# A change to a kernel

A Trainium2 kernel in raw Bass. Each change is traced through the code before it is run; then its result is given, and at the end why.

## The inputs

From the reference program:

~~~python
kernel_name = 'mk_gps_d2_gnn_r8_033a6d'
~~~

The reference program's inputs, by name, type and shape:

~~~text
x: float32 [6250, 256]
src: int32 [200000]
dst: int32 [200000]
edge_weight: float32 [200000]
L0_gnn_W: float32 [256, 256]
L0_mix_wq: float32 [256, 256]
L0_mix_bq: float32 [256]
L0_mix_wk: float32 [256, 256]
L0_mix_bk: float32 [256]
L0_mix_wv: float32 [256, 256]
L0_mix_bv: float32 [256]
L0_mix_wo: float32 [256, 256]
L0_mix_bo: float32 [256]
L0_ffn_router_w: float32 [8, 256]
L0_ffn_w1: float32 [8, 256, 256]
L0_ffn_b1: float32 [8, 256]
L0_ffn_w2: float32 [8, 256, 256]
L0_ffn_b2: float32 [8, 256]
L1_gnn_W: float32 [256, 256]
L1_gnn_b: float32 [256]
L1_gnn_W1: float32 [256, 256]
L1_gnn_b1: float32 [256]
L1_gnn_W2: float32 [256, 256]
L1_gnn_b2: float32 [256]
L1_mix_w_qkv: float32 [256, 768]
L1_mix_b_qkv: float32 [768]
L1_mix_norm_g: float32 [256]
L1_mix_norm_b: float32 [256]
L1_mix_w_fc1: float32 [256, 768]
L1_mix_b_fc1: float32 [768]
L1_mix_w_fc2: float32 [768, 256]
L1_mix_b_fc2: float32 [256]
L1_ffn_router_w1: float32 [256, 128]
L1_ffn_router_b1: float32 [128]
L1_ffn_router_w2: float32 [128, 6]
L1_ffn_router_b2: float32 [6]
L1_ffn_expert_w1: float32 [6, 256, 256]
L1_ffn_expert_b1: float32 [6, 256]
L1_ffn_expert_w2: float32 [6, 256, 256]
L1_ffn_expert_b2: float32 [6, 256]
L1_ffn_expert_w3: float32 [6, 256, 256]
L1_ffn_expert_b3: float32 [6, 256]
~~~

## The kernel

This version passes the check below. Parts that the changes do not touch are left out, as marked.

~~~python
from contextlib import ExitStack
import numpy as np
import concourse.bass as bass
from concourse import mybir
F32, I32, U32 = mybir.dt.float32, mybir.dt.int32, mybir.dt.uint32
ALU = mybir.AluOpType
ACT = mybir.ActivationFunctionType
AX = mybir.AxisListType
P = 128
N, D, E = 6250, 256, 200000
T = 125
NT = N // T
G = NT // 2
GN = 2 * T
KD = D // P
EC = -(-E // P)
TAIL = E - (P - 1) * EC
HALF = 8
CHUNKS = -(-((P * EC + NT * (P - 1)) // P) // (2 * HALF)) * 2 * HALF
RING = 2 * HALF
BANKS = 4
FIRST = 9 * 32
SC = 16
MAGIC = 1.5 * 2.0 ** 23
EPS = 1e-5
E0, E1 = 8, 6
KC = (P - 1 + CHUNKS) // P
class Chain:
    def __init__(self, engine, sem):
        self.engine, self.sem, self.base, self.n = engine, sem, 0, 0
    def begin(self, index, steps):
        self.start, self.steps = self.base + self.n, steps
        self.base, self.n = index * steps + self.start, 0
    def end(self, trips):
        assert self.n == self.steps, (self.n, self.steps)
        self.base, self.n = self.start + trips * self.steps, 0
    def did(self, instruction):
        instruction.then_inc(self.sem, 1)
        self.n += 1
    def settle(self):
        self.engine.wait_ge(self.sem, self.base + self.n)
    def settle_apart(self):
        self.settle()
        self.apart()
    def apart(self):
        self.engine.sem_inc(self.spare, 1)
    def link(self, instruction):
        self.did(instruction)
        self.settle()
def apart(nc, m):
    nc.gpsimd.sem_inc(m.pool_spare, 1)
def tile_of(view, t, width):
    return view[0:T, bass.ds(t, 1), 0:width].rearrange("p a b -> p (a b)")
class Memory:
    def __init__(self, nc, ctx):
        def sb(name, shape, dt=F32):
            return ctx.enter_context(nc.sbuf_tensor(name, shape, dt))
        self.x = sb("x_res", [P, NT, D + 1])
        self.acc = sb("acc", [P, NT, D])
        self.flat = self.acc[:, :, :].rearrange("p a b -> p (a b)")
        parts = (RING * (D + 1), RING * T, CHUNKS, 2 * (CHUNKS + HALF))
        self.region = sb("gather_region", [P, sum(parts)])
        at = [sum(parts[:n]) for n in range(5)]
        rows, hot, dst, lew = (self.region[:, at[n]:at[n + 1]] for n in range(4))
        self.rows = rows.rearrange("p (s d) -> p s d", s=RING)
        self.hot = hot.rearrange("p (s n) -> p s n", s=RING)
        self.dst = dst.bitcast(I32)
        self.lew = lew.rearrange("p (c f) -> p c f", f=2)
        self.blk = sb("chunk_tile", [1, KC * P], I32)
        self.idx = sb("idx_stage", [P, 2, HALF], I32)
        self.w = sb("weights", [P, 12, KD, D])
        self.ident = sb("ident", [P, P])
        self.iota = sb("iota_free", [P, P])
        self.iota_i = sb("iota_int", [P, P], I32)
        self.row_bias = sb("row_bias", [P, 7, D])
        self.col_bias = sb("col_bias", [P, 48])
        self.mean = sb("mean", [P, NT])
        self.rstd = sb("rstd", [P, NT])
        self.dinv = sb("dinv", [P, NT])
        self.stats = sb("stats", [P, 2, 6])
        self.mv = sb("mean_var", [P, 2, 2])
        self.work = sb("work", [P, 22, D])
        self.small = sb("small", [P, 256])
        self.chain = Chain(nc.vector, ctx.enter_context(nc.semaphore("vector_done")))
        self.pool_spare = ctx.enter_context(nc.semaphore("pool_waited"))
        self.chain.spare = ctx.enter_context(nc.semaphore("vector_waited"))
        self.row_in = [ctx.enter_context(nc.semaphore(f"row_in_{s}")) for s in range(RING)]
        self.ps = ctx.enter_context(nc.psum_tensor("ps", [P, 8, 512], F32))
        self.table = [nc.dram_tensor(f"table{n}", (N, D), F32, kind="Internal").ap() for n in range(2)]
        self.sorted = nc.dram_tensor("sorted_edges", (P * CHUNKS, 2), F32, kind="Internal").ap()
        self.chunk_dram = nc.dram_tensor("chunk_tile_dram", (P * KC,), I32, kind="Internal").ap()
COL = {"bq": 0, "gnn_b": 2, "gnn_b1": 4, "bq1": 6, "norm_g": 8, "norm_b": 10, "fc1": 12,
       "router_b1": 18, "expert": 20}
ROW = {"bk": 0, "bv": 1, "bo": 2, "bk1": 3, "bv1": 4, "fc2": 5, "gnn_b2": 6}
def norm_stats(nc, dve, chain, m):
# ... lines 96 to 108 left out
    inverse_root(nc, chain, m.rstd[0:T, :], var[0:T, :], EPS, m.small[0:T, 64:64 + NT], m.small[0:T, 128:128 + NT])
def inverse_root(nc, chain, out, value, add, half, guess):
    chain.link(nc.vector.tensor_scalar(half, value, add, None, ALU.add))
    chain.link(nc.vector.tensor_scalar(guess.bitcast(I32), half.bitcast(I32), 1, None, ALU.arith_shift_right))
    chain.link(nc.vector.tensor_scalar(out.bitcast(I32), guess.bitcast(I32), -1.0, float(0x5F3759DF), ALU.mult, ALU.add))
    chain.link(nc.vector.tensor_scalar(half, half, -0.5, None, ALU.mult))
    for _ in range(3):
        chain.link(nc.vector.tensor_tensor(guess, out, out, ALU.mult))
        chain.link(nc.vector.tensor_tensor(guess, guess, half, ALU.mult))
        chain.link(nc.vector.scalar_tensor_tensor(out, guess, 1.5, out, ALU.add, ALU.mult))
def group_stats(nc, chain, m, tiles, root):
    chain.apart()
    for k in range(2):
        chain.did(nc.vector.bn_stats(m.stats[0:T, k, :], tiles[k]))
    chain.settle_apart()
    for k in range(2):
        chain.did(nc.vector.bn_aggr(m.mv[0:T, k, :], m.stats[0:T, k, :]))
    chain.settle()
    inverse_root(nc, chain, root, m.mv[0:T, :, 1], EPS, m.small[0:T, 10:12], m.small[0:T, 12:14])
STATS_STEPS = 2 + 2 + 13
def normalise(nc, m, out, g, k):
    t = g * 2 + k
    return nc.vector.tensor_scalar(out, tile_of(m.x, t, D), m.mean[0:T, bass.ds(t, 1)], m.rstd[0:T, bass.ds(t, 1)],
                                   ALU.subtract, ALU.mult)
def transpose_group(nc, m, bank, tiles):
    for h in range(KD):
        for k in range(2):
            last = nc.tensor.transpose(m.ps[:, bank, h * GN + k * T:h * GN + (k + 1) * T],
                                       tiles[0:T, k, h * P:(h + 1) * P], m.ident[0:T, 0:T])
    return last
def rows_times(nc, out, xT, w, start=True, stop=True):
    for h in range(KD):
        last = nc.tensor.matmul(out, xT(h), w(h), start=start and h == 0, stop=stop and h == KD - 1)
    return last
def edges_and_mix0(nc, m, sem, a):
    src_i, dst_i, ew, blk, loc, mask, scan, pos = (m.flat[:, n * EC:(n + 1) * EC] for n in range(8))
# ... lines 145 to 148 left out
    small = m.small
    cnt, base, start, tri = small[:, 0:NT], small[:, NT:2 * NT], small[:, 2 * NT:3 * NT], m.rows[:, 0, 0:P]
# ... lines 151 to 158 left out
    X_LOADS = 5 + 5 + 7 + 8
    x_dram = a["x"].rearrange("(t p) d -> p t d", p=T)
    W = m.work
# ... lines 162 to 171 left out
    ps = m.ps
# ... lines 173 to 181 left out
    bq = [m.col_bias[:, COL["bq"] + h:COL["bq"] + h + 1] for h in range(2)]
    def scatter(pool, first, h, count, stage_count):
        nc.gpsimd.tensor_copy(st_addr[:, h, 0:count], addr[:, bass.ds(first, count)]).then_inc(staged, 1)
        nc.gpsimd.tensor_copy(st_rec[:, h, 0:count, :].rearrange("p c f -> p (c f)"),
                              rec[:, bass.ds(first * 2, 2 * count)]).then_inc(staged, 1)
        pool.wait_ge(staged, stage_count)
        apart(nc, m)
        for j in range(count):
            nc.gpsimd.indirect_dma_start(
                out=m.sorted, out_offset=bass.IndirectOffsetOnAxis(ap=st_addr[:, h, j:j + 1], axis=0),
                in_=st_rec[:, h, j, :], in_offset=None).then_inc(scattered[h], 16)
    with nc.Block() as block:
        @block.sync
        def _(sp):
            sp.wait_ge(pads_set, 3)
            for src, to in ((a["src"], src_i), (a["dst"], dst_i), (a["edge_weight"], ew)):
                for lo, hi in ((0, 112), (112, P - 1)):
                    sp.dma_start(to[lo:hi, :], src[lo * EC:hi * EC].rearrange("(p c) -> p c", c=EC)).then_inc(edges_in, 16)
                sp.dma_start(to[P - 1:P, 0:TAIL], src[(P - 1) * EC:E].rearrange("(p c) -> p c", c=TAIL)).then_inc(edges_in, 16)
            sp.wait_ge(zeroed, 1)
            sp.dma_start(m.sorted.rearrange("(p c) f -> p (c f)", p=P), zeros[:, 0:2 * CHUNKS]).then_inc(sorted_zero, 16)
# ... lines 203 to 218 left out
            sp.wait_ge(of_out, 16)
            sp.dma_start(m.blk[:, :], m.chunk_dram.rearrange("(a c) -> a c", a=1)).then_inc(of_in, 16)
            sp.wait_ge(of_in, 16)
            to = m.table[0].rearrange("(t p) d -> p t d", p=T)
            with sp.Fori(0, G) as g:
                sp.wait_ge(table_ready, g + 1)
                sp.dma_start(to[:, bass.ds(g * 2, 2), :], table_sb[0:T, :, :]).then_inc(table_out, 16)
            sp.wait_ge(table_out, 16 * G)
        @block.gpsimd
        def _(pool):
            nc.gpsimd.iota(m.iota_i[:, :], [[1, P]], base=0, channel_multiplier=0).then_inc(made, 1)
            nc.gpsimd.memset(m.ident[:, :], 0.0).then_inc(made, 1)
            nc.gpsimd.memset(ones, 1.0).then_inc(made, 1)
            nc.gpsimd.memset(m.x[:, :, D:D + 1], 0.0).then_inc(made, 1)
            nc.gpsimd.iota(of_i, [[1, KC]], base=0, channel_multiplier=KC).then_inc(made, 1)
            pool.wait_ge(made, 5)
            nc.gpsimd.tensor_copy(m.iota[:, :], m.iota_i[:, :]).then_inc(made, 1)
            nc.gpsimd.tensor_copy(at, of_i).then_inc(made, 1)
            nc.gpsimd.affine_select(out=m.ident[:, :], in_=m.ident[:, :], compare_op=ALU.not_equal, fill=1.0,
                                    base=0, pattern=[[-1, P]], channel_multiplier=1).then_inc(made, 1)
            nc.gpsimd.affine_select(out=tri, in_=ones, compare_op=ALU.is_ge, fill=0.0,
                                    base=-1, pattern=[[1, P]], channel_multiplier=-1).then_inc(made, 1)
            nc.gpsimd.memset(zeros, 0.0).then_inc(zeroed, 1)
            pool.wait_ge(sorted_zero, 16)
            pool.wait_ge(placed, 1)
            trips, first = EC // (2 * SC), FIRST // (2 * SC)
            for lo, hi in ((0, first), (first, trips)):
                if lo:
                    pool.wait_ge(placed, 2)
                with pool.Fori(lo, hi) as i:
                    for h in range(2):
                        pool.wait_ge(scattered[h], i * (16 * SC))
                        scatter(pool, i * (2 * SC) + h * SC, h, SC, i * 4 + 2 * (h + 1))
            left = EC - trips * 2 * SC
            for h in range(2):
                count = min(SC, left - h * SC)
                if count > 0:
                    pool.wait_ge(scattered[h], trips * 16 * SC)
                    scatter(pool, trips * 2 * SC + h * SC, h, count, trips * 4 + 2 * (h + 1))
            pool.wait_ge(scattered[0], 16 * (trips * SC + min(SC, left)))
            pool.wait_ge(scattered[1], 16 * (trips * SC + max(0, left - SC)))
        @block.vector
        def _(dve):
# ... lines 262 to 272 left out
            with dve.Fori(0, NT) as b:
# ... lines 274 to 276 left out
                chain.end(NT)
            nc.vector.memset(small[:, 5 * NT:5 * NT + 1], 0.0).then_inc(counted, 1)
            dve.wait_ge(totalled, 1)
            chain.link(nc.vector.tensor_scalar(chunks, m.ps[:, 1, 0:NT], 1.0 / P, (P - 1.0) / P - 0.5 + 0.5 / P, ALU.mult, ALU.add))
# ... lines 281 to 344 left out
            for h in range(2):
                nc.vector.tensor_tensor(kvd[:, h, :], ps[:, 4, 129 * h:129 * h + P], same, ALU.mult).then_inc(kvd_ready, 1)
                nc.vector.tensor_scalar(ksd[:, h, :], same, ps[:, 4, 129 * h + P:129 * h + P + 1], None, ALU.mult).then_inc(kvd_ready, 1)
            with dve.Fori(0, G) as g:
                chain.begin(g, 5)
# ... lines 350 to 364 left out
                dve.wait_ge(y_done, g)
                nc.vector.tensor_tensor(oT, ps[:, 5, 0:2 * GN].rearrange("p (h c) -> p h c", h=2), rn, ALU.mult).then_inc(oT_ready, 1)
                xg = m.x[0:T, bass.ds(g * 2, 2), 0:D]
                dve.wait_ge(y_done, g + 1)
                chain.link(nc.vector.tensor_tensor(xg, xg, ps[0:T, 7, :].rearrange("p (k d) -> p k d", k=2), ALU.add))
                nc.vector.tensor_tensor(xg, xg, m.row_bias[0:T, ROW["bo"], :].unsqueeze(1).to_broadcast([T, 2, D]), ALU.add).then_inc(y_added, 1)
                chain.end(G)
        @block.scalar
        def _(act):
            with act.Fori(0, G) as g:
                act.wait_ge(tp_done, g + 1)
                act.wait_ge(proj, g * 3)
                nc.scalar.copy(xT, ps[:, 0, 0:2 * GN].rearrange("p (h c) -> p h c", h=2)).then_inc(xT_ready, 1)
                act.wait_ge(proj, g * 3 + 1)
                act.wait_ge(table_out, g * 16)
                nc.scalar.copy(table_sb[0:T, :, :], ps[0:T, 1, :].rearrange("p (k d) -> p k d", k=2)).then_inc(table_ready, 1)
                act.wait_ge(km_ready, g + 1)
                nc.scalar.activation(ke[0:T, :, :], kf[0:T, :, :], ACT.Exp).then_inc(ke_ready, 1)
            act.wait_ge(table_out, 16 * G)
            with act.Fori(0, G) as g:
                act.wait_ge(qtp, g + 1)
                act.wait_ge(q_done, g)
                nc.scalar.copy(xT, ps[:, 0, 0:2 * GN].rearrange("p (h c) -> p h c", h=2)).then_inc(qxT, 1)
                act.wait_ge(qm_ready, g * 2 + 2)
                nc.scalar.activation(qe, qm, ACT.Exp).then_inc(qe_ready, 1)
        @block.tensor
        def _(pe):
            pe.wait_ge(made, 9)
            pe.wait_ge(counted, 1)
            nc.tensor.matmul(m.ps[:, 0, 0:NT], tri, cnt, start=True, stop=True)
            nc.tensor.matmul(m.ps[:, 1, 0:NT], ones, cnt, start=True, stop=True).then_inc(totalled, 1)
            pe.wait_ge(x_in, 16 * X_LOADS)
            pe.wait_ge(set_up, 1)
# ... lines 398 to 445 left out
def mix1(nc, m, sem):
    W, ps = m.work, m.ps
    xn, xT, k_sb, v_sb = W[:, 0:2, :], W[:, 2:4, 0:GN], W[:, 4:6, :], W[:, 6:8, :]
    qT, x2, ln, hT = W[:, 4:6, 0:GN], W[:, 6:8, :], W[:, 8:10, :], W[:, 10:12, 0:GN]
    h1 = W[:, 12:18, 0:GN]
    logit, prob = W[:, 18, 0:P].rearrange("p (h e) -> p h e", h=2), W[:, 18, P:2 * P].rearrange("p (h e) -> p h e", h=2)
    diag, attnT = W[:, 19, :].rearrange("p (h e) -> p h e", h=2), W[:, 20, :].rearrange("p (h e) -> p h e", h=2)
# ... lines 453 to 456 left out
    col = lambda name, h: m.col_bias[:, COL[name] + h:COL[name] + h + 1]
    both = lambda bank: ps[0:T, bank, :].rearrange("p (k d) -> p k d", k=2)
    halves = lambda bank: ps[:, bank, 0:2 * GN].rearrange("p (h c) -> p h c", h=2)
    row = lambda name: m.row_bias[0:T, ROW[name], :].unsqueeze(1).to_broadcast([T, 2, D])
    second = G * RING
    last_chunks = second + G * 3 * RING
    def vector(dve, half):
        chain = m.chain
        nc.vector.memset(zero, 0.0).then_inc(s["set"], 1)
        nc.vector.memset(diag, 0.0).then_inc(s["set"], 1)
        with dve.Fori(0, G) as g:
            dve.wait_ge(s["tp"], g)
            for k in range(2):
                normalise(nc, m, xn[0:T, k, :], g, k).then_inc(s["xn"], 1)
            half(g * RING, 0)
            for bank, to, name in ((3, k_sb, "k"), (5, v_sb, "v")):
                dve.wait_ge(s["kv"], g)
                dve.wait_ge(s[name], g + 1)
                nc.vector.tensor_tensor(to[0:T, :, :], both(bank), row(name[0] == "k" and "bk1" or "bv1"), ALU.add).then_inc(s[name + "_sb"], 1)
            half(g * RING, 1)
        dve.wait_ge(s["kv"], G)
        for h in range(2):
            for b in range(2):
                chain.did(nc.vector.tensor_copy(logit[64 * b:64 * b + 64, h, :],
                                                ps[64 * b:64 * b + 64, 4, h * P + 64 * b:h * P + 64 * b + 64]))
        chain.settle()
        chain.link(nc.vector.tensor_reduce(mx, logit, AX.X, ALU.max))
        nc.vector.tensor_tensor(logit, logit, mx.unsqueeze(2).to_broadcast([P, 2, 64]), ALU.subtract).then_inc(s["logits"], 1)
        dve.wait_ge(s["exp"], 1)
        chain.link(nc.vector.tensor_reduce(sm, prob, AX.X, ALU.add))
        chain.link(nc.vector.reciprocal(sm, sm))
        dve.wait_ge(s["set"], 2)
        for h in range(2):
            for b in range(2):
                lo, hi = 64 * b, 64 * b + 64
                nc.vector.tensor_scalar(diag[lo:hi, h, lo:hi], prob[lo:hi, h, :], sm[lo:hi, h:h + 1], None, ALU.mult).then_inc(s["attn"], 1)
        with dve.Fori(0, G) as g:
            chain.begin(g, 1 + STATS_STEPS + 3)
# ... lines 495 to 503 left out
            group_stats(nc, chain, m, [x2[0:T, k, :] for k in range(2)], rs)
            dve.wait_ge(s["ln_tp"], g)
            for k in range(2):
                nc.vector.tensor_scalar(ln[0:T, k, :], x2[0:T, k, :], m.mv[0:T, k, 0:1], rs[:, k:k + 1],
                                        ALU.subtract, ALU.mult).then_inc(s["ln"], 1)
            xg = m.x[0:T, bass.ds(g * 2, 2), 0:D]
            dve.wait_ge(s["ln"], 2 * g + 2)
            chain.link(nc.vector.tensor_tensor(x2[0:T, :, :], x2[0:T, :, :], row("fc2"), ALU.add))
            chain.link(nc.vector.tensor_tensor(xg, xg, x2[0:T, :, :], ALU.add))
            for n in (1, 2, 3):
                half(base, n)
            dve.wait_ge(s["fc2"], g + 1)
            chain.link(nc.vector.tensor_tensor(xg, xg, both(7), ALU.add))
            nc.vector.memset(m.small[0:1, 20:21], 0.0).then_inc(s["x2"], 1)
            half(base, 4)
            half(base, 5)
            chain.end(G)
        half(last_chunks, 0)
        half(last_chunks, 1)
    def scalar(act):
        with act.Fori(0, G) as g:
            act.wait_ge(s["tp"], g + 1)
            act.wait_ge(s["v"], g)
            nc.scalar.copy(xT, halves(2)).then_inc(s["xT"], 1)
        act.wait_ge(s["logits"], 1)
        nc.scalar.activation(prob, logit, ACT.Exp, scale=64.0 ** -0.5).then_inc(s["exp"], 1)
        act.wait_ge(s["attn_tp"], 1)
        nc.scalar.copy(attnT, ps[:, 7, 0:2 * P].rearrange("p (h e) -> p h e", h=2)).then_inc(s["attnT"], 1)
        with act.Fori(0, G) as g:
            act.wait_ge(s["btp"], g + 1)
            act.wait_ge(s["q"], g)
            nc.scalar.copy(xT, halves(2)).then_inc(s["bxT"], 1)
            act.wait_ge(s["q"], g + 1)
            act.wait_ge(s["xf"], g)
            for h in range(2):
                nc.scalar.activation(qT[:, h, :], halves(3)[:, h, :], ACT.Identity, bias=col("bq1", h)).then_inc(s["qT"], 1)
            act.wait_ge(s["ln_tp"], g + 1)
            act.wait_ge(s["fc1"], 3 * g)
            for h in range(2):
                nc.scalar.activation(hT[:, h, :], halves(2)[:, h, :], ACT.Identity, bias=col("norm_b", h),
                                     scale=col("norm_g", h)).then_inc(s["hT"], 1)
            act.wait_ge(s["fc2"], g)
            for o in range(6):
                act.wait_ge(s["fc1"], 3 * g + o // 2 + 1)
                nc.scalar.activation(h1[:, o, :], halves(4 + o // 2)[:, o % 2, :], ACT.Gelu, bias=col("fc1", o)).then_inc(s["h1"], 1)
    def tensor(pe, products):
        pe.wait_ge(s["set"], 2)
        nc.tensor.matmul(ps[:, 4, 0:D], zero[:, 0:P], zero, start=True, stop=False, skip_group_check=True)
        with pe.Fori(0, G) as g:
            pe.wait_ge(s["xn"], g * 2 + 2)
            pe.wait_ge(s["xT"], g)
            transpose_group(nc, m, 2, xn).then_inc(s["tp"], 1)
            products(g * RING, 0, 0, 4)
            pe.wait_ge(s["xT"], g + 1)
            for n, bank, name in ((1, 3, "k"), (2, 5, "v")):
                pe.wait_ge(s[name + "_sb"], g)
                for k in range(2):
                    last = rows_times(nc, ps[0:T, bank, k * D:(k + 1) * D], lambda h: xT[:, h, k * T:(k + 1) * T],
                                      lambda h: m.w[:, 3 + n, h, :])
                last.then_inc(s[name], 1)
            products(g * RING, 0, 4, 8)
            products(g * RING, 1, 0, 2)
            pe.wait_ge(s["k_sb"], g + 1)
            pe.wait_ge(s["v_sb"], g + 1)
            for k in range(2):
                for h in range(2):
                    last = nc.tensor.matmul(ps[:, 4, h * P:(h + 1) * P], k_sb[0:T, k, h * P:(h + 1) * P],
                                            v_sb[0:T, k, h * P:(h + 1) * P], start=False, stop=False, skip_group_check=True)
            last.then_inc(s["kv"], 1)
            products(g * RING, 1, 2, 8)
        pe.wait_ge(s["attn"], 4)
        for h in range(2):
            last = nc.tensor.transpose(ps[:, 7, h * P:(h + 1) * P], diag[:, h, :], m.ident[:, :])
        last.then_inc(s["attn_tp"], 1)
        pe.wait_ge(s["attnT"], 1)
        with pe.Fori(0, G) as g:
            pe.wait_ge(s["bxn"], g * 2 + 2)
            pe.wait_ge(s["hT"], 2 * g)
            base = g * (3 * RING) + second
            transpose_group(nc, m, 2, xn).then_inc(s["btp"], 1)
            products(base, 0, 0, 4)
            pe.wait_ge(s["bxT"], g + 1)
            pe.wait_ge(s["x2"], g)
            for o in range(2):
                for h in range(2):
# ... lines 589 to 593 left out
            for k in range(2):
                for h in range(2):
                    last = nc.tensor.matmul(ps[0:T, 3, k * D + h * P:k * D + (h + 1) * P], qT[:, h, k * T:(k + 1) * T],
                                            attnT[:, h, :], start=True, stop=True)
            last.then_inc(s["xf"], 1)
            products(base, 1)
            pe.wait_ge(s["ln"], 2 * g + 2)
            transpose_group(nc, m, 2, ln).then_inc(s["ln_tp"], 1)
            products(base, 2, 0, 4)
            pe.wait_ge(s["hT"], 2 * g + 2)
            for o in range(6):
                if o % 2 == 0:
                    pe.wait_ge(s["h1"], 6 * g)
                for h in range(2):
                    last = nc.tensor.matmul(halves(4 + o // 2)[:, o % 2, :], m.w[:, 6 + o // 2, h, (o % 2) * P:(o % 2 + 1) * P],
                                            hT[:, h, :], start=h == 0, stop=h == 1)
                if o % 2:
                    last.then_inc(s["fc1"], 1)
                if o == 1:
                    products(base, 2, 4, 8)
            products(base, 3)
            pe.wait_ge(s["h1"], 6 * g + 6)
            pe.wait_ge(s["x2"], g)
            for k in range(2):
                for c in range(6):
                    last = nc.tensor.matmul(ps[0:T, 7, k * D:(k + 1) * D], h1[:, c, k * T:(k + 1) * T],
                                            m.w[:, 9 + c // 2, c % 2, :], start=c == 0, stop=c == 5)
            last.then_inc(s["fc2"], 1)
            products(base, 4)
            products(base, 5)
        products(last_chunks, 0)
        products(last_chunks, 1)
    return {"vector": vector, "scalar": scalar, "tensor": tensor}
def gather_sums(nc, m, sem, a, layer):
    width = D + 1 if layer == 0 else D
    into = m.x if layer == 0 else m.acc
    banks = 4 if layer == 0 else 2
    raw = m.flat[:, 2 * E0 * 2 * D:2 * E0 * 2 * D + 2 * CHUNKS]
    raw_v = raw.rearrange("p (c f) -> p c f", f=2)
    spare = m.work[:, :, :].rearrange("p a b -> p (a b)")
    vi, lo = spare[:, 0:CHUNKS].bitcast(I32), spare[:, CHUNKS:2 * CHUNKS].bitcast(I32)
    loaded, decoded, ones_set, idx_in = sem(f"loaded{layer}"), sem(f"decoded{layer}"), sem(f"ones_set{layer}"), sem(f"idx{layer}")
    row_in, before = m.row_in, 16 * (CHUNKS // RING) * layer
    hot_ready, summed, bank_free = sem(f"hot{layer}"), sem(f"chunk_sum{layer}"), sem(f"bank_free{layer}")
    trips = CHUNKS // RING
    mix = mix1(nc, m, sem) if layer else None
    with nc.Block() as block:
        @block.sync
        def _(sp):
            if layer == 0:
                sp.dma_start(raw, m.sorted.rearrange("(p c) f -> p (c f)", p=P)).then_inc(loaded, 16)
                sp.wait_ge(loaded, 16)
                for n, name in enumerate(("L0_ffn_w1", "L0_ffn_w2")):
                    sp.dma_start(m.flat[:, n * E0 * 2 * D:(n + 1) * E0 * 2 * D].rearrange("p (e n) -> p e n", n=D),
                                 a[name].rearrange("e (k p) n -> p (e k) n", p=P)).then_inc(loaded, 16)
                sp.wait_ge(loaded, 48)
            else:
                rows = m.table[1].rearrange("(t p) d -> p t d", p=T)
                for n in range(5):
                    sp.dma_start(m.acc[0:T, 10 * n:10 * n + 10, :], rows[:, 10 * n:10 * n + 10, :]).then_inc(loaded, 16)
                sp.wait_ge(loaded, 80)
        @block.gpsimd
        def _(pool):
            nc.gpsimd.memset(m.rows[:, :, D:D + 1], 1.0).then_inc(ones_set, 1)
            pool.wait_ge(decoded, 1)
            def fetch(i, h, used):
                pool.wait_ge(summed, used)
                nc.gpsimd.tensor_copy(m.idx[:, h % 2, :], m.dst[:, bass.ds(i * RING + h * HALF, HALF)]).then_inc(idx_in, 1)
                pool.wait_ge(idx_in, i * 2 + h + 1)
                apart(nc, m)
                for j in range(HALF):
                    s = (h % 2) * HALF + j
                    nc.gpsimd.indirect_dma_start(
                        out=m.rows[:, s, 0:D], out_offset=None, in_=m.table[layer],
                        in_offset=bass.IndirectOffsetOnAxis(ap=m.idx[:, h % 2, j:j + 1], axis=0)).then_inc(row_in[s], 16)
            fetch(0, 0, 0)
            with pool.Fori(0, trips - 1) as i:
                fetch(i, 1, i * RING)
                fetch(i, 2, i * RING + HALF)
            fetch(trips - 1, 1, (trips - 1) * RING)
            for s in range(RING):
                pool.wait_ge(row_in[s], 16 * trips + before)
        @block.vector
        def _(dve):
            chain = m.chain
            if layer == 0:
                dve.wait_ge(loaded, 16)
                chain.did(nc.vector.memset(m.lew[:, CHUNKS:CHUNKS + HALF, :], 0.0))
                chain.link(nc.vector.tensor_copy(vi, raw_v[:, :, 0]))
                chain.did(nc.vector.tensor_scalar(lo, vi, P - 1, None, ALU.bitwise_and))
                chain.did(nc.vector.tensor_scalar(m.dst, vi, 7, None, ALU.arith_shift_right))
                chain.settle()
                chain.did(nc.vector.tensor_copy(m.lew[:, 0:CHUNKS, 0], lo))
                chain.did(nc.vector.tensor_copy(m.lew[:, 0:CHUNKS, 1], raw_v[:, :, 1]))
                chain.settle()
            for b in range(banks):
                nc.vector.memset(m.small[0:1, b:b + 1], 0.0).then_inc(bank_free, 1)
            nc.vector.memset(m.small[0:1, banks:banks + 1], 0.0).then_inc(decoded, 1)
            def build(base, n):
                if n > 0:
                    dve.wait_ge(summed, base + (n - 1) * HALF)
                for j in range(HALF):
                    c = base + (n * HALF + j)
                    nc.vector.tensor_scalar(m.hot[:, (n % 2) * HALF + j, :], m.iota[:, 0:T],
                                            m.lew[:, bass.ds(c, 1), 0], m.lew[:, bass.ds(c, 1), 1],
                                            ALU.is_equal, ALU.mult).then_inc(hot_ready, 1)
            def half(base, n):
                build(base, n + 1)
                nc.vector.reg_load(regs, m.blk[0:1, bass.ds(base + n * HALF, HALF)])
                for j in range(HALF):
                    t = nc.vector.snap(regs[j], min_val=0, max_val=NT - 1)
                    c = base + (n * HALF + j)
                    dve.wait_ge(summed, c + 1)
                    dve.wait_ge(bank_free, c + banks)
                    to = tile_of(into, t, width)
                    nc.vector.tensor_tensor(to, to, m.ps[0:T, j % banks, 0:width], ALU.add).then_inc(bank_free, 1)
            regs = [nc.vector.alloc_register(f"tile{layer}_{j}") for j in range(HALF)]
            build(0, 0)
            if layer == 0:
                with dve.Fori(0, trips) as i:
                    half(i * RING, 0)
                    half(i * RING, 1)
            else:
                dve.wait_ge(loaded, 80)
                mix["vector"](dve, half)
            for r in regs:
                nc.vector.free_register(r)
        if layer:
            @block.scalar
            def _(act):
                mix["scalar"](act)
        @block.tensor
        def _(pe):
            pe.wait_ge(ones_set, 1)
            def products(base, n, lo=0, hi=HALF):
                for j in range(lo, hi):
                    c, s = base + (n * HALF + j), (n % 2) * HALF + j
                    pe.wait_ge(row_in[s], base + (n // 2) * RING + 16 + before)
                    pe.wait_ge(hot_ready, c + 1)
                    pe.wait_ge(bank_free, c + 1)
                    nc.tensor.matmul(m.ps[0:T, j % banks, 0:width], m.hot[:, s, :], m.rows[:, s, 0:width],
                                     start=True, stop=True).then_inc(summed, 1)
            if layer == 0:
                with pe.Fori(0, trips) as i:
                    products(i * RING, 0)
                    products(i * RING, 1)
            else:
                mix["tensor"](pe, products)
def experts(nc, m, sem, a, layer, out=None):
    EX, DEEP = (E0, 2) if layer == 0 else (E1, 3)
    W, ps = m.work, m.ps
    w = (m.flat if layer == 0 else m.region)[:, 0:EX * DEEP * 2 * D].rearrange("p (e k n) -> p e k n", k=KD, n=D)
    xn, xT = W[:, 0:2, :], W[:, 2:4, 0:GN]
# ... lines 747 to 758 left out
    NR = 128 if layer else EX
# ... lines 760 to 766 left out
    halves = lambda bank: ps[:, bank, 0:2 * GN].rearrange("p (h c) -> p h c", h=2)
    col = lambda n: m.col_bias[:, COL["expert"] + n:COL["expert"] + n + 1]
    YS = EX + 1
    loads = 0
    if out is not None:
        to = out.rearrange("(t p) d -> p t d", p=T)
    with nc.Block() as block:
# ... lines 774 to 783 left out
        def _(sp):
            with nc.allow_non_contiguous_dma(reason="biases and router weights, one channel in each partition"):
# ... lines 786 to 791 left out
                for name, at in cols:
                    sp.dma_start(m.col_bias[:, COL["expert"] + at:COL["expert"] + at + 2 * EX],
                                 a[name].rearrange("e (h p) -> p (e h)", p=P)).then_inc(s["in"], 16)
            sp.dma_start(b_out, a[rows]).then_inc(s["in"], 16)
            if layer == 1:
                for name, at in parts:
                    sp.dma_start(w[:, at:at + EX, :, :].rearrange("p e k n -> p (e k) n"),
                                 a[name].rearrange("e (k p) n -> p (e k) n", p=P)).then_inc(s["in"], 16)
            else:
# ... lines 801 to 807 left out
                with sp.Fori(0, G) as g:
                    sp.wait_ge(s["table"], 2 * g + 2)
                    sp.dma_start(to_table[:, bass.ds(g * 2, 2), :], y_tab[0:T, :, :]).then_inc(s["table_out"], 16)
                sp.wait_ge(s["table_out"], 16 * G)
                sp.wait_ge(s["w_in"], 16 * len(parts1))
            if out is not None:
                with sp.Fori(0, G) as g:
                    sp.wait_ge(s["group"], g + 1)
                    sp.dma_start(to[:, bass.ds(g * 2, 2), :], m.x[0:T, bass.ds(g * 2, 2), 0:D]).then_inc(s["stored"], 16)
                sp.wait_ge(s["stored"], 16 * G)
        @block.vector
        def _(dve):
# ... lines 820 to 829 left out
            def sums(g):
                dve.wait_ge(s["tp"], g)
                for k in range(2):
                    t = g * 2 + k
                    nc.vector.tensor_scalar(agg[0:T, k, :], tile_of(m.acc, t, D), m.dinv[0:T, bass.ds(t, 1)], None, ALU.mult).then_inc(s["agg"], 1)
            def prepare(g):
                if layer == 1:
                    xg = m.x[0:T, bass.ds(g * 2, 2), 0:D]
                    dve.wait_ge(s["head"], g + 1)
                    chain.link(nc.vector.tensor_tensor(xg, xg, ps[0:T, 1, :].rearrange("p (k d) -> p k d", k=2), ALU.add))
                    chain.link(nc.vector.tensor_tensor(xg, xg, m.row_bias[0:T, ROW["gnn_b2"], :].unsqueeze(1).to_broadcast([T, 2, D]), ALU.add))
                group_stats(nc, chain, m, [tile_of(m.x, g * 2 + k, D) for k in range(2)], root)
                dve.wait_ge(s["tp"], g)
                for k in range(2):
                    nc.vector.tensor_scalar(xn[0:T, k, :], tile_of(m.x, g * 2 + k, D), m.mv[0:T, k, 0:1], root[:, k:k + 1],
                                            ALU.subtract, ALU.mult).then_inc(s["xn"], 1)
            def next_table(g):
                group_stats(nc, chain, m, [tile_of(m.x, g * 2 + k, D) for k in range(2)], root)
                both = bass.ds(g * 2, 2)
                chain.did(nc.vector.tensor_scalar(m.mean[0:T, both], m.mv[0:T, :, 0], 0.0, None, ALU.add))
                chain.did(nc.vector.tensor_scalar(m.rstd[0:T, both], root, 0.0, None, ALU.add))
                chain.link(nc.vector.tensor_tensor(ry, root, m.dinv[0:T, both], ALU.mult))
                dve.wait_ge(s["table_out"], 16 * g)
                for k in range(2):
                    nc.vector.tensor_scalar(y_tab[0:T, k, :], tile_of(m.x, g * 2 + k, D), m.mv[0:T, k, 0:1], ry[:, k:k + 1],
                                            ALU.subtract, ALU.mult).then_inc(s["table"], 1)
                dve.wait_ge(s["table"], 2 * g + 2)
            if layer == 1:
# ... lines 858 to 902 left out
            def turn(g, last):
# ... lines 904 to 910 left out
                for n in range(YS):
# ... lines 912 to 915 left out
                    if n < EX:
# ... lines 917 to 919 left out
                        chain.settle()
                        nc.vector.memset(m.small[0:1, 6:7], 0.0).then_inc(s["added"], 1)
                    else:
                        nc.vector.tensor_tensor(xg, xg, y, ALU.add).then_inc(s["added"], 1)
                        dve.wait_ge(s["added"], g * YS + YS)
                if layer == 1:
                    nc.vector.memset(m.small[0:1, 7:8], 0.0).then_inc(s["group"], 1)
                else:
                    next_table(g)
# ... lines 929 to 936 left out
        def _(act):
            def head(g, stage):
                if stage == 0:
                    act.wait_ge(s["agg_tp"], g + 1)
                    act.wait_ge(s["head"], g)
                    nc.scalar.copy(aT, halves(0)).then_inc(s["aT"], 1)
                elif stage == 1:
                    act.wait_ge(s["h7"], g + 1)
                    act.wait_ge(s["hid"], g)
                    for h in range(2):
                        nc.scalar.activation(h7T[:, h, :], halves(1)[:, h, :], ACT.Identity,
                                             bias=m.col_bias[:, COL["gnn_b"] + h:COL["gnn_b"] + h + 1]).then_inc(s["h7T"], 1)
                else:
                    act.wait_ge(s["hid"], g + 1)
                    for h in range(2):
                        nc.scalar.activation(aT[:, h, :], halves(0)[:, h, :], ACT.Relu,
                                             bias=m.col_bias[:, COL["gnn_b1"] + h:COL["gnn_b1"] + h + 1]).then_inc(s["hidT"], 1)
            if layer == 1:
                for stage in range(3):
                    head(0, stage)
            act.wait_ge(s["tp"], 1)
            nc.scalar.copy(xT, halves(0)).then_inc(s["xT"], 1)
            def evacuate(g, e, bank, to, ready, wrote, readers, func, bias):
                act.wait_ge(s[ready], g * EX + e + 1)
                per, count = readers
                act.wait_ge(s[per], g * count + max(e - 1, 0))
                for h in range(2):
                    ins = nc.scalar.activation(to[:, h, :], halves(bank)[:, h, :], func, bias=col(bias + h))
                ins.then_inc(s[wrote], 1)
            def turn(g, last):
                if layer == 1:
                    act.wait_ge(s["rh"], g + 1)
                    nc.scalar.activation(rT, ps[:, 1, 16:16 + GN], ACT.Relu, bias=m.col_bias[:, COL["router_b1"]:COL["router_b1"] + 1]).then_inc(s["rT"], 1)
                for step in range(nsteps):
                    if step < EX:
# ... lines 972 to 1024 left out
            def square(g, e, at, of, bank, done, free):
                pe.wait_ge(s[free], g * EX + max(e - 1, 0))
                for o in range(2):
                    for h in range(2):
                        last = nc.tensor.matmul(ps[:, bank, o * GN:(o + 1) * GN], w[:, at + e, h, o * P:(o + 1) * P], of[:, h, :],
                                                start=h == 0, stop=h == 1)
                last.then_inc(s[done], 1)
            def rows_out(g, e):
                pe.wait_ge(s["h" if DEEP == 2 else "h2"], g * EX + e + 1)
                pe.wait_ge(s["added"], g * YS + max(e - 1, 0))
                of = (hid if DEEP == 2 else hid2)[e % 2]
                for k in range(2):
                    last = rows_times(nc, ps[0:T, 4 + e % 2, k * D:(k + 1) * D], lambda h: of[:, h, k * T:(k + 1) * T],
                                      lambda h: w[:, (DEEP - 1) * EX + e, h, :])
                last.then_inc(s["y"], 1)
# ... lines 1040 to 1083 left out
def gps_kernel(nc, a, out):
    ctx = ExitStack()
    with ctx:
        m = Memory(nc, ctx)
        def sem(name):
            return ctx.enter_context(nc.semaphore(name))
        edges_and_mix0(nc, m, sem, a)
        gather_sums(nc, m, sem, a, 0)
        experts(nc, m, sem, a, 0)
        gather_sums(nc, m, sem, a, 1)
        experts(nc, m, sem, a, 1, out)
_INS = ("x src dst edge_weight L0_gnn_W L0_mix_wq L0_mix_bq L0_mix_wk L0_mix_bk L0_mix_wv L0_mix_bv L0_mix_wo L0_mix_bo "
# ... lines 1096 to 1099 left out
def kernel(**inputs):
# ... lines 1101 to 1104 left out
    for name in _INS:
# ... lines 1106 to 1110 left out
        a[name] = nc.dram_tensor(f"in_{name}", v.shape, mybir.dt.from_np(v.dtype), kind="ExternalInput").ap()
    out = nc.dram_tensor("out", (N, D), F32, kind="ExternalOutput").ap()
# ... lines 1113 to 1116 left out
~~~

## The check

Each version is built for the chip and then run in the instruction-level simulator with its race detector on. The run must end, and the outputs must be finite and agree with the reference within bounds. A version can fail by a data race, a semaphore race, a deadlock, NaN or inf, wrong values, a read of memory that it has not written, or a refusal by the build. The simulator fills memory that was never written with NaN and refuses most reads of bytes that still belong to an earlier tile.

## Change 1, to the kernel above

~~~diff
--- before.py
+++ after.py
@@ -18,7 +18,6 @@
 HALF = 8
 CHUNKS = -(-((P * EC + NT * (P - 1)) // P) // (2 * HALF)) * 2 * HALF
 RING = 2 * HALF
-BANKS = 4
 FIRST = 9 * 32
 SC = 16
 MAGIC = 1.5 * 2.0 ** 23
@@ -67,7 +66,7 @@
         self.dst = dst.bitcast(I32)
         self.lew = lew.rearrange("p (c f) -> p c f", f=2)
         self.blk = sb("chunk_tile", [1, KC * P], I32)
-        self.idx = sb("idx_stage", [P, 2, HALF], I32)
+        self.idx = sb("idx_stage", [P, 4, HALF], I32)
         self.w = sb("weights", [P, 12, KD, D])
         self.ident = sb("ident", [P, P])
         self.iota = sb("iota_free", [P, P])
@@ -469,10 +468,10 @@
             for k in range(2):
                 normalise(nc, m, xn[0:T, k, :], g, k).then_inc(s["xn"], 1)
             half(g * RING, 0)
-            for bank, to, name in ((3, k_sb, "k"), (5, v_sb, "v")):
+            for bank, to, name, bias in ((3, k_sb, "k", "bk1"), (5, v_sb, "v", "bv1")):
                 dve.wait_ge(s["kv"], g)
                 dve.wait_ge(s[name], g + 1)
-                nc.vector.tensor_tensor(to[0:T, :, :], both(bank), row(name[0] == "k" and "bk1" or "bv1"), ALU.add).then_inc(s[name + "_sb"], 1)
+                nc.vector.tensor_tensor(to[0:T, :, :], both(bank), row(bias), ALU.add).then_inc(s[name + "_sb"], 1)
             half(g * RING, 1)
         dve.wait_ge(s["kv"], G)
         for h in range(2):
@@ -513,7 +512,7 @@
             for n in (1, 2, 3):
                 half(base, n)
             dve.wait_ge(s["fc2"], g + 1)
-            chain.link(nc.vector.tensor_tensor(xg, xg, both(7), ALU.add))
+            chain.link(nc.vector.tensor_tensor(xg, xg, both(3), ALU.add))
             nc.vector.memset(m.small[0:1, 20:21], 0.0).then_inc(s["x2"], 1)
             half(base, 4)
             half(base, 5)
@@ -528,7 +527,7 @@
         act.wait_ge(s["logits"], 1)
         nc.scalar.activation(prob, logit, ACT.Exp, scale=64.0 ** -0.5).then_inc(s["exp"], 1)
         act.wait_ge(s["attn_tp"], 1)
-        nc.scalar.copy(attnT, ps[:, 7, 0:2 * P].rearrange("p (h e) -> p h e", h=2)).then_inc(s["attnT"], 1)
+        nc.scalar.copy(attnT, ps[:, 3, 0:2 * P].rearrange("p (h e) -> p h e", h=2)).then_inc(s["attnT"], 1)
         with act.Fori(0, G) as g:
             act.wait_ge(s["btp"], g + 1)
             act.wait_ge(s["q"], g)
@@ -545,7 +544,7 @@
             act.wait_ge(s["fc2"], g)
             for o in range(6):
                 act.wait_ge(s["fc1"], 3 * g + o // 2 + 1)
-                nc.scalar.activation(h1[:, o, :], halves(4 + o // 2)[:, o % 2, :], ACT.Gelu, bias=col("fc1", o)).then_inc(s["h1"], 1)
+                nc.scalar.activation(h1[:, o, :], halves(4 + o // 2 % 2)[:, o % 2, :], ACT.Gelu, bias=col("fc1", o)).then_inc(s["h1"], 1)
     def tensor(pe, products):
         pe.wait_ge(s["set"], 2)
         nc.tensor.matmul(ps[:, 4, 0:D], zero[:, 0:P], zero, start=True, stop=False, skip_group_check=True)
@@ -573,7 +572,7 @@
             products(g * RING, 1, 2, 8)
         pe.wait_ge(s["attn"], 4)
         for h in range(2):
-            last = nc.tensor.transpose(ps[:, 7, h * P:(h + 1) * P], diag[:, h, :], m.ident[:, :])
+            last = nc.tensor.transpose(ps[:, 3, h * P:(h + 1) * P], diag[:, h, :], m.ident[:, :])
         last.then_inc(s["attn_tp"], 1)
         pe.wait_ge(s["attnT"], 1)
         with pe.Fori(0, G) as g:
@@ -603,20 +602,20 @@
             pe.wait_ge(s["hT"], 2 * g + 2)
             for o in range(6):
                 if o % 2 == 0:
-                    pe.wait_ge(s["h1"], 6 * g)
+                    pe.wait_ge(s["h1"], 6 * g + (2 if o == 4 else 0))
                 for h in range(2):
-                    last = nc.tensor.matmul(halves(4 + o // 2)[:, o % 2, :], m.w[:, 6 + o // 2, h, (o % 2) * P:(o % 2 + 1) * P],
+                    last = nc.tensor.matmul(halves(4 + o // 2 % 2)[:, o % 2, :], m.w[:, 6 + o // 2, h, (o % 2) * P:(o % 2 + 1) * P],
                                             hT[:, h, :], start=h == 0, stop=h == 1)
                 if o % 2:
                     last.then_inc(s["fc1"], 1)
-                if o == 1:
-                    products(base, 2, 4, 8)
+                if o in (1, 3):
+                    products(base, 2, 3 + o, 5 + o)
             products(base, 3)
             pe.wait_ge(s["h1"], 6 * g + 6)
             pe.wait_ge(s["x2"], g)
             for k in range(2):
                 for c in range(6):
-                    last = nc.tensor.matmul(ps[0:T, 7, k * D:(k + 1) * D], h1[:, c, k * T:(k + 1) * T],
+                    last = nc.tensor.matmul(ps[0:T, 3, k * D:(k + 1) * D], h1[:, c, k * T:(k + 1) * T],
                                             m.w[:, 9 + c // 2, c % 2, :], start=c == 0, stop=c == 5)
             last.then_inc(s["fc2"], 1)
             products(base, 4)
@@ -627,7 +626,7 @@
 def gather_sums(nc, m, sem, a, layer):
     width = D + 1 if layer == 0 else D
     into = m.x if layer == 0 else m.acc
-    banks = 4 if layer == 0 else 2
+    banks = (0, 1, 6, 7)
     raw = m.flat[:, 2 * E0 * 2 * D:2 * E0 * 2 * D + 2 * CHUNKS]
     raw_v = raw.rearrange("p (c f) -> p c f", f=2)
     spare = m.work[:, :, :].rearrange("p a b -> p (a b)")
@@ -636,6 +635,7 @@
     row_in, before = m.row_in, 16 * (CHUNKS // RING) * layer
     hot_ready, summed, bank_free = sem(f"hot{layer}"), sem(f"chunk_sum{layer}"), sem(f"bank_free{layer}")
     trips = CHUNKS // RING
+    assert trips % 2 == 1
     mix = mix1(nc, m, sem) if layer else None
     with nc.Block() as block:
         @block.sync
@@ -657,20 +657,24 @@
             nc.gpsimd.memset(m.rows[:, :, D:D + 1], 1.0).then_inc(ones_set, 1)
             pool.wait_ge(decoded, 1)
             def fetch(i, h, used):
-                pool.wait_ge(summed, used)
-                nc.gpsimd.tensor_copy(m.idx[:, h % 2, :], m.dst[:, bass.ds(i * RING + h * HALF, HALF)]).then_inc(idx_in, 1)
-                pool.wait_ge(idx_in, i * 2 + h + 1)
+                if used is not None:
+                    pool.wait_ge(summed, used)
+                nc.gpsimd.tensor_copy(m.idx[:, h % 4, :], m.dst[:, bass.ds(i * 4 * HALF + h * HALF, HALF)]).then_inc(idx_in, 1)
+                pool.wait_ge(idx_in, i * 4 + h + 1)
                 apart(nc, m)
                 for j in range(HALF):
                     s = (h % 2) * HALF + j
+                    if used is not None and j == HALF // 2:
+                        pool.wait_ge(summed, used + HALF // 2)
+                        apart(nc, m)
                     nc.gpsimd.indirect_dma_start(
                         out=m.rows[:, s, 0:D], out_offset=None, in_=m.table[layer],
-                        in_offset=bass.IndirectOffsetOnAxis(ap=m.idx[:, h % 2, j:j + 1], axis=0)).then_inc(row_in[s], 16)
-            fetch(0, 0, 0)
-            with pool.Fori(0, trips - 1) as i:
-                fetch(i, 1, i * RING)
-                fetch(i, 2, i * RING + HALF)
-            fetch(trips - 1, 1, (trips - 1) * RING)
+                        in_offset=bass.IndirectOffsetOnAxis(ap=m.idx[:, h % 4, j:j + 1], axis=0)).then_inc(row_in[s], 16)
+            fetch(0, 0, None)
+            fetch(0, 1, None)
+            with pool.Fori(0, (trips - 1) // 2) as i:
+                for h in range(2, 6):
+                    fetch(i, h, i * 4 * HALF + (h - 2) * HALF + HALF // 2)
             for s in range(RING):
                 pool.wait_ge(row_in[s], 16 * trips + before)
         @block.vector
@@ -686,29 +690,28 @@
                 chain.did(nc.vector.tensor_copy(m.lew[:, 0:CHUNKS, 0], lo))
                 chain.did(nc.vector.tensor_copy(m.lew[:, 0:CHUNKS, 1], raw_v[:, :, 1]))
                 chain.settle()
-            for b in range(banks):
+            for b in range(len(banks)):
                 nc.vector.memset(m.small[0:1, b:b + 1], 0.0).then_inc(bank_free, 1)
-            nc.vector.memset(m.small[0:1, banks:banks + 1], 0.0).then_inc(decoded, 1)
-            def build(base, n):
-                if n > 0:
-                    dve.wait_ge(summed, base + (n - 1) * HALF)
+            nc.vector.memset(m.small[0:1, 4:5], 0.0).then_inc(decoded, 1)
+            def build(base, n, j):
+                c = base + (n * HALF + j)
+                nc.vector.tensor_scalar(m.hot[:, (n % 2) * HALF + j, :], m.iota[:, 0:T],
+                                        m.lew[:, bass.ds(c, 1), 0], m.lew[:, bass.ds(c, 1), 1],
+                                        ALU.is_equal, ALU.mult).then_inc(hot_ready, 1)
+            def half(base, n):
+                nc.vector.reg_load(regs, m.blk[0:1, bass.ds(base + n * HALF, HALF)])
+                dve.wait_ge(summed, base + n * HALF)
                 for j in range(HALF):
-                    c = base + (n * HALF + j)
-                    nc.vector.tensor_scalar(m.hot[:, (n % 2) * HALF + j, :], m.iota[:, 0:T],
-                                            m.lew[:, bass.ds(c, 1), 0], m.lew[:, bass.ds(c, 1), 1],
-                                            ALU.is_equal, ALU.mult).then_inc(hot_ready, 1)
-            def half(base, n):
-                build(base, n + 1)
-                nc.vector.reg_load(regs, m.blk[0:1, bass.ds(base + n * HALF, HALF)])
-                for j in range(HALF):
+                    build(base, n + 1, j)
                     t = nc.vector.snap(regs[j], min_val=0, max_val=NT - 1)
                     c = base + (n * HALF + j)
                     dve.wait_ge(summed, c + 1)
-                    dve.wait_ge(bank_free, c + banks)
+                    dve.wait_ge(bank_free, c + len(banks))
                     to = tile_of(into, t, width)
-                    nc.vector.tensor_tensor(to, to, m.ps[0:T, j % banks, 0:width], ALU.add).then_inc(bank_free, 1)
+                    nc.vector.tensor_tensor(to, to, m.ps[0:T, banks[j % 4], 0:width], ALU.add).then_inc(bank_free, 1)
             regs = [nc.vector.alloc_register(f"tile{layer}_{j}") for j in range(HALF)]
-            build(0, 0)
+            for j in range(HALF):
+                build(0, 0, j)
             if layer == 0:
                 with dve.Fori(0, trips) as i:
                     half(i * RING, 0)
@@ -731,7 +734,7 @@
                     pe.wait_ge(row_in[s], base + (n // 2) * RING + 16 + before)
                     pe.wait_ge(hot_ready, c + 1)
                     pe.wait_ge(bank_free, c + 1)
-                    nc.tensor.matmul(m.ps[0:T, j % banks, 0:width], m.hot[:, s, :], m.rows[:, s, 0:width],
+                    nc.tensor.matmul(m.ps[0:T, banks[j % 4], 0:width], m.hot[:, s, :], m.rows[:, s, 0:width],
                                      start=True, stop=True).then_inc(summed, 1)
             if layer == 0:
                 with pe.Fori(0, trips) as i:
~~~

### Trace

1. The hunks in order.
   - `BANKS` is removed.
   - `idx_stage` goes from 2 to 4 slots.
   - The `bk1`/`bv1` choice is rewritten.
   - Vector reads fc2 from bank 3 instead of 7.
   - The attention transpose and its copy move from bank 7 to 3.
   - Gelu and fc1 use banks 4, 5, 4 instead of 4, 5, 6, with a new `h1` wait at o == 4 and half 2's products split in two.
   - The fc2 matmul writes bank 3.
   - The gather uses banks (0, 1, 6, 7) in both layers.
   - An assert on `trips` is added.
   - `fetch` is re-indexed and waits per half slot.
   - `build` becomes one chunk, interleaved with the adds.

2. Constants. EC = 1563. P\*EC + 50\*127 = 206414, and // 128 gives 1612, so CHUNKS = 101\*16 = 1616 and `trips` = 101. The assert holds. G = 25, second = 400, and last_chunks = 400 + 1200 = 1600. Coverage ends at 1616. `BANKS` appears in no other printed line, and gather_sums is printed whole with each `banks` use converted.

3. Space, in bytes per partition: x 51400, acc 51200, region (4112+2000+1616+3248)\*4 = 43904, blk 6656 (KC = 13), idx 128, w 24576, ident and both iotas 1536, row_bias 7168, col_bias 192, mean/rstd/dinv 600, stats and mv 64, work 22528, small 1024. The sum is 210976. About 208 KiB is usable, so about 1,800 bytes remain. The change added 64.

4. Fetch coverage. Let H = 4i+h. H = 0 and 1 come first, then i = 0..49 with h = 2..5 gives H = 2..201. That is 202 halves, each once. The slice start 32i+8h equals 8H. `idx_in` is waited at H+1, the exact copy count. Each `row_in[s]` gets 101 increments of 16, matching `16 * trips + before`.

5. Are row slots overwritten while being read? At H the first wait is `summed` >= 8(H-2)+4. At H = 2 this is 4, so products 0..3 have read slots 0..3. At j = 4 the wait becomes 8, freeing slots 4..7. At i = 25, h = 3 (H = 103) the waits are 812 and 816, against chunks 808..815. At H = 201 they are 1596 and 1600. Each slot is free before its DMA, and its old DMA had met the product's `row_in` wait. So no two DMAs share a semaphore in flight, which is what the Trainium skill's DMA page asks (one semaphore per in-flight slot).

6. Is an index slot rewritten while an indirect DMA reads it? The copy at H writes slot H%4, last used by H-4. `summed` >= 8(H-2)+4 includes all products of H-4, and each waited for its row DMA. H-3 is covered too; only H-2 and H-1 may be in flight, in other slots. In layer 1 the first four slots follow layer 0's closing waits on every `row_in`. In-flight row DMAs stay at 16 at most, as many as there are row slots.

7. Does the unconditional start of H = 0 and 1 lose an order? The removed waits were for `summed` >= 0. `decoded` still precedes the copies. The ones column D is disjoint from the DMA's 0:D, and `ones_set` gates the products.

8. Product banks. Bases are multiples of 16, so `banks[j % 4]` is the bank for c%4. Product c reuses the bank of c-4, whose add brings `bank_free` to 4+(c-4)+1 = c+1, exactly the wait. For c = 0..3 the four memsets supply it. The add's wait c+4 means adds 0..c-1 have finished, so two adds to one tile are ordered. A 257-column fp32 output fits a 512-column bank.

9. Hot slots. In half n, `dve.wait_ge(summed, base + n * HALF)` precedes all builds of half n+1, whose slots were last read by half n-1. At base 0, n = 0 writes slots 8..15, unused so far. At base 0, n = 1 waits 8 and rewrites 0..7. In the last half c reaches 1616+7 = 1623, inside `lew`'s 1624 entries and zeroed. Vector's queue is FIFO, so `hot_ready` >= c+1 names chunk c's build.

10. Can interleaving block TensorE? Product c (c >= 8) needs the build issued just before the vector's wait for product c-8, already issued by then. In phase 1 at g = 0, `products(…,1,0,2)` needs hot 8 and 9 and adds 4 and 5, all inside vector's `half(…,0)`. That half needs only products up to 7, issued earlier. TensorE then waits `k_sb`, which vector reaches after the half. No cycle. Four banks require less vector progress than layer 1's two did.

11. Phase 2, g = 0, base 400. Half 1's products (408..415) need adds to 411. Vector posts `ln` before `half(base, 1)`, so it gets there without needing `ln_tp` of this g. Half 2's products 4..5 follow o == 1 and 6..7 follow o == 3; `3 + o, 5 + o` gives (4,6) and (6,8), with no gap. Vector's halves 2 and 3 need only those and `products(base, 3)`, and fc2 comes after them on both sides. The placement of vector's half 0 and some phase 2 PE lines are left out. The printed change leaves that order alone.

12. Bank 4 reuse. At o == 4 TensorE waits `h1` >= 6g+2: ScalarE is FIFO, so Gelu 0 and 1, the readers of bank 4, are done. Those need `fc1` >= 3g+1, posted at o == 1, and `fc2` >= g from the previous trip, so no loop. At g+1, o == 0 waits 6(g+1), covering Gelu 4 and 5. Bank 4's phase 1 sums were read before `attn`, which TensorE awaits. Each fc1 group has `start` at h == 0 and closes before the next opens in that bank, so the `has_written` clearing named in the Trainium skill's PSUM page hurts no open sum.

13. Bank 3 reuse. The transpose waits `attn` >= 4, after vector's last k read. ScalarE copies the result, and TensorE waits `attnT` before the q matmuls. Is the xf result still unread when fc2 overwrites it? fc2 waits `h1` >= 6g+6, through hT and `ln_tp`, then `ln`, which follows x2's statistics. The lines forming x2 are left out, but ln reads x2. After the fc2 add, `chain.link` settles, `x2` is posted, and the next q matmuls wait `x2` >= g. So q, xf and fc2 alternate in order, and ScalarE's qT read precedes xf, which consumes qT.

14. Do the gather's banks 6 and 7 meet a mixing user? Printed mix1 lines now use 2, 3, 4 and 5. Layer 0's block and the expert blocks are separate blocks. The left-out definitions at 453 to 456 and the body at 495 to 503 are unchanged and cannot be read for a bank 6 or 7.

15. Marker memsets. In layer 1 columns 3 and 4 of `m.small` row 0 are now also written at the start. If a statistic such as `mx` occupies them, it is written much later, after a half whose `bank_free` >= 4 covers columns 0..3 and whose `summed` wait implies `decoded`, covering column 4. Nothing printed keeps live data there.

16. Pool additions. The mid-fetch `pool.wait_ge` is followed by `apart`, like the `idx_in` wait. `pool_waited` is never waited on in printed code. Operands remain SBUF for Pool and PSUM for Vector, Scalar and TensorE only.

17. Weighing. Every moved bank and slot has a count that matches its last reader. The riskiest new access is fc2's write into bank 3, closed by `pe.wait_ge(s["h1"], 6 * g + 6)` against the xf read and by `pe.wait_ge(s["x2"], g)` against the next q. Next is the early fetch into half a ring, closed by `used + HALF // 2`. Remaining risk sits in unseen mix1 lines. The forecast is that this version passes.

Verdict before the run: it passes the check (chance of passing: 88 in 100).

### Result

The version passed the check.

## Why change 1 passed

A near version failed with a data race:

~~~text
RaceCondition: Single-core race (core 0)
WRITE(idx_stage) without proper synchronization with prior op READ(idx_stage) that updates row_in_4 to 16, but this WRITE only waited on row_in_4 >= 0.
Prior Instruction I-1066 :  PL DMACopy out=[dt.float32@gather_region_set+1028:[[10976, 128], [1, 256]]] in=[dt.float32@table0_set:[[256, 6250], [1, 256]], dt.int32@idx_stage_set+4:[[16, 128], [1, 1]], R[Pool_last_index_1064]] queue=qPoolDynamic mode=Copy oob_is_err=True cce_op=AluOpType.bypass single_packet=False ant_dge_precooked=False  update:S[row_in_4]+=16
[cut]
~~~

From that version to this one (the hunks that bear on the fault; 4 others are left out):

~~~diff
--- before.py
+++ after.py
@@ -68,5 +67,5 @@
         self.lew = lew.rearrange("p (c f) -> p c f", f=2)
         self.blk = sb("chunk_tile", [1, KC * P], I32)
-        self.idx = sb("idx_stage", [P, 2, HALF], I32)
+        self.idx = sb("idx_stage", [P, 4, HALF], I32)
         self.w = sb("weights", [P, 12, KD, D])
         self.ident = sb("ident", [P, P])
@@ -660,6 +660,6 @@
                 if used is not None:
                     pool.wait_ge(summed, used)
-                nc.gpsimd.tensor_copy(m.idx[:, h % 2, :], m.dst[:, bass.ds(i * RING + h * HALF, HALF)]).then_inc(idx_in, 1)
-                pool.wait_ge(idx_in, i * 2 + h + 1)
+                nc.gpsimd.tensor_copy(m.idx[:, h % 4, :], m.dst[:, bass.ds(i * 4 * HALF + h * HALF, HALF)]).then_inc(idx_in, 1)
+                pool.wait_ge(idx_in, i * 4 + h + 1)
                 apart(nc, m)
                 for j in range(HALF):
@@ -670,10 +670,10 @@
                     nc.gpsimd.indirect_dma_start(
                         out=m.rows[:, s, 0:D], out_offset=None, in_=m.table[layer],
-                        in_offset=bass.IndirectOffsetOnAxis(ap=m.idx[:, h % 2, j:j + 1], axis=0)).then_inc(row_in[s], 16)
+                        in_offset=bass.IndirectOffsetOnAxis(ap=m.idx[:, h % 4, j:j + 1], axis=0)).then_inc(row_in[s], 16)
             fetch(0, 0, None)
             fetch(0, 1, None)
-            with pool.Fori(0, trips - 1) as i:
-                fetch(i, 2, i * RING + HALF // 2)
-                fetch(i, 3, i * RING + HALF + HALF // 2)
+            with pool.Fori(0, (trips - 1) // 2) as i:
+                for h in range(2, 6):
+                    fetch(i, h, i * 4 * HALF + (h - 2) * HALF + HALF // 2)
             for s in range(RING):
                 pool.wait_ge(row_in[s], 16 * trips + before)
~~~

The early refill is the weak place. `fetch` for half H copies eight indices once `summed` reaches 8(H-2)+4, so the last four row DMAs of half H-2 may still be reading their indices. The copy goes to `m.idx[:, h % 4, :]`, last used by half H-4. The wait covers every product of H-4 and H-3, and each product waited for its `row_in`. Only H-2 and H-1 can be outstanding, and they use other slots.

The near version had `m.idx[:, h % 2, :]` in a two-slot buffer. Its `fetch(i, 2, i * RING + HALF // 2)` at i = 0 waited for `summed` >= 4 and overwrote slot 0. I-1066 reads `idx_stage_set+4`, column 4 of slot 0, and updates `row_in_4`. Four products imply arrival in rows 0 to 3 only, hence "only waited on row_in_4 >= 0". The later `pool.wait_ge(summed, used + HALF // 2)` protects rows 4 to 7, but stands after the index copy.

The deciding rule comes from the message: a write must be ordered after the DMA that reads those bytes. The four-slot index needs `i * 4 * HALF`, `idx_in` at `i * 4 + h + 1`, and four fetches per trip so that `h % 4` names the slot. Behaviour on a chip is not run.

The trace in hindsight. Step 6 decided it: slot H%4 was last used by H-4, and 8(H-2)+4 = 8H-12 exceeds the 8H-24 products that finish H-4 and the 8H-16 that finish H-3. Step 5 closed the row slots separately, with waits 812 and 816 at H = 103. Steps 11, 13, 14 and 15 leaned on left-out mix1 lines: the place of vector's half 0, the forming of x2, a possible use of bank 6 or 7, and the columns of `mx`. The pass settles those doubts for the simulator only.

To carry over. When a gather's refill is allowed to start after half of a batch is consumed, check the index staging buffer apart from the row slots: its rewrite must be ordered after every row DMA that reads its old indices, or go to another slot.
